# Moving the last edge batch, the lane stitching and the first loads of the output stage ahead of the final group of expert tiles

A Trainium2 kernel in raw Bass, reviewed for correctness before it was run.

## The reference

~~~python
import numpy as np
import jax
import jax.numpy as jnp
def _softmax(x, axis=-1):
    return jax.nn.softmax(x, axis=axis)
def _gelu(x):
    return jax.nn.gelu(x, approximate=True)
def _silu(x):
    return jax.nn.silu(x)
def _sigmoid(x):
    return jax.nn.sigmoid(x)
def _layernorm(x, axis=-1, eps=1e-05):
    m = jnp.mean(x, axis=axis, keepdims=True)
    v = jnp.var(x, axis=axis, keepdims=True)
    return (x - m) / jnp.sqrt(v + eps)
def _scatter_add(tgt, idx, src, axis=0):
    return tgt.at[idx].add(src)
def _segment_sum(src, seg, n):
    return jax.ops.segment_sum(src, seg, n)
kernel_name = 'mk_gps_d1_gnn_r8_88f187'
def setup_inputs(seed: int=0):
    np.random.seed(seed)
    _w = jnp.asarray
    def _rec_inputs():
        import jax
        import jax.numpy as jnp
        _gk = jax.random.key(seed)
        x = -0.0006008 + 1.001 * jax.random.normal(jax.random.fold_in(_gk, 1), (12500, 256), jnp.float32)
        _s = jax.random.randint(jax.random.fold_in(_gk, 2), (100000,), 0, 12500, jnp.int32)
        _d = jax.random.randint(jax.random.fold_in(_gk, 3), (100000,), 0, 12500, jnp.int32)
        _loop = jnp.arange(12500, dtype=jnp.int32)
        src = jnp.concatenate([_s, _d, _loop])
        dst = jnp.concatenate([_d, _s, _loop])
        _o = jnp.argsort(dst, stable=True)
        src = src[_o]
        dst = dst[_o]
        return (x, src, dst)
    x, src, dst = _rec_inputs()
    def _L0_gnn_setup():
        import jax, jax.numpy as jnp
        import numpy as np
        N_NODES = 1250
        N_EDGES = 40000
        D_IN = 256
        D_OUT = 256
        key = jax.random.key(seed)
        k1, k2, k3, k4 = jax.random.split(key, 4)
        x = jax.random.normal(k1, (N_NODES, D_IN), dtype=jnp.float32)
        edge_index = jax.random.randint(k2, (2, N_EDGES), 0, N_NODES, dtype=jnp.int64)
        weight = jax.random.normal(k3, (2 * D_IN, D_OUT), dtype=jnp.float32) / np.sqrt(2 * D_IN)
        bias = jax.random.normal(k4, (D_OUT,), dtype=jnp.float32)
        return {'x': x, 'edge_index': edge_index, 'weight': weight, 'bias': bias}
    _L0_gnn_all = _L0_gnn_setup()
    _L0_gnn_in = {k: v for k, v in _L0_gnn_all.items() if k in ('weight', 'bias')}
    del _L0_gnn_all
    def _L0_mix_setup():
        import jax, jax.numpy as jnp
        import numpy as np
        HEADS = 8
        DIM_HEAD = 64
        EPS = 1e-05
        def _inst_norm_lastdim(t):
            mu = jnp.mean(t, axis=-1, keepdims=True)
            var = jnp.mean(jnp.square(t - mu), axis=-1, keepdims=True)
            return (t - mu) * jax.lax.rsqrt(var + EPS)
        key = jax.random.key(seed)
        k1, k2, k3, k4 = jax.random.split(key, 4)
        b, n, dim = (4, 1024, 256)
        inner = HEADS * DIM_HEAD
        x = jax.random.normal(k1, (b, n, dim), dtype=jnp.float32)
        Wqkv = jax.random.normal(k2, (3 * inner, dim), dtype=jnp.float32) * (1.0 / np.sqrt(dim))
        Wout = jax.random.normal(k3, (dim, inner), dtype=jnp.float32) * (1.0 / np.sqrt(inner))
        bout = jax.random.normal(k4, (dim,), dtype=jnp.float32) * 0.01
        return {'x': x, 'Wqkv': Wqkv, 'Wout': Wout, 'bout': bout}
    _L0_mix_all = _L0_mix_setup()
    _L0_mix_in = {k: v for k, v in _L0_mix_all.items() if k in ('Wqkv', 'Wout', 'bout')}
    del _L0_mix_all
    def _L0_ffn_setup():
        import jax, jax.numpy as jnp
        import numpy as np
        B, N, D = (16, 512, 256)
        NUM_EXPERTS, TOP_K, HEADS = (4, 2, 4)
        N_EDGES = 131072
        LN_EPS = 1e-05
        def _layernorm(x, g, b):
            mu = x.mean(-1, keepdims=True)
            var = ((x - mu) ** 2).mean(-1, keepdims=True)
            return (x - mu) * jax.lax.rsqrt(var + LN_EPS) * g + b
        def _forward(x, edge_index, W_gat, att_src, att_dst, b_gat, ln_gamma, ln_beta, W1, b1, W2, b2):
            Bc, Nc, Dc = x.shape
            M = Bc * Nc
            x_flat = x.reshape(M, Dc)
            h = (x_flat @ W_gat).reshape(M, HEADS, NUM_EXPERTS)
            loops = jnp.arange(M, dtype=edge_index.dtype)
            src = jnp.concatenate([edge_index[0], loops])
            dst = jnp.concatenate([edge_index[1], loops])
            a_src = (h * att_src).sum(-1)
            a_dst = (h * att_dst).sum(-1)
            e = jax.nn.leaky_relu(a_src[src] + a_dst[dst], negative_slope=0.2)
            e_max = jax.ops.segment_max(e, dst, num_segments=M)
            ee = jnp.exp(e - e_max[dst])
            denom = jax.ops.segment_sum(ee, dst, num_segments=M)
            alpha = ee / (denom[dst] + 1e-16)
            msg = h[src] * alpha[:, :, None]
            agg = jax.ops.segment_sum(msg, dst, num_segments=M).reshape(M, HEADS * NUM_EXPERTS) + b_gat
            scores = _layernorm(agg, ln_gamma, ln_beta).reshape(M, HEADS, NUM_EXPERTS).mean(1)
            scores = scores.reshape(Bc, Nc, NUM_EXPERTS)
            topk_s, topk_i = jax.lax.top_k(scores, TOP_K)
            w = jax.nn.softmax(topk_s, axis=-1)
            out = jnp.zeros_like(x)
            for ei in range(NUM_EXPERTS):
                g = jnp.where(topk_i == ei, w, 0.0).sum(-1)
                hh = jax.nn.gelu(x @ W1[ei] + b1[ei], approximate=False)
                out = out + g[..., None] * (hh @ W2[ei] + b2[ei])
            return out
        key = jax.random.key(seed)
        ks = jax.random.split(key, 8)
        s = 0.05
        return {'x': jax.random.normal(ks[0], (B, N, D), jnp.float32), 'W_gat': jax.random.normal(ks[1], (D, HEADS * NUM_EXPERTS), jnp.float32) * s, 'att_src': jax.random.normal(ks[2], (HEADS, NUM_EXPERTS), jnp.float32) * s, 'att_dst': jax.random.normal(ks[3], (HEADS, NUM_EXPERTS), jnp.float32) * s, 'b_gat': jnp.zeros((HEADS * NUM_EXPERTS,), jnp.float32), 'ln_gamma': jnp.ones((HEADS * NUM_EXPERTS,), jnp.float32), 'ln_beta': jnp.zeros((HEADS * NUM_EXPERTS,), jnp.float32), 'W1': jax.random.normal(ks[4], (NUM_EXPERTS, D, 2 * D), jnp.float32) * s, 'b1': jnp.zeros((NUM_EXPERTS, 2 * D), jnp.float32), 'W2': jax.random.normal(ks[5], (NUM_EXPERTS, 2 * D, D), jnp.float32) * s, 'b2': jnp.zeros((NUM_EXPERTS, D), jnp.float32), 'edge_index': jax.random.randint(ks[6], (2, N_EDGES), 0, B * N, jnp.int32)}
    _L0_ffn_all = _L0_ffn_setup()
    _L0_ffn_in = {k: v for k, v in _L0_ffn_all.items() if k in ('W_gat', 'att_src', 'att_dst', 'b_gat', 'ln_gamma', 'ln_beta', 'W1', 'b1', 'W2', 'b2', 'edge_index')}
    del _L0_ffn_all
    return {'x': x, 'src': src, 'dst': dst, 'L0_gnn_weight': _L0_gnn_in['weight'], 'L0_gnn_bias': _L0_gnn_in['bias'], 'L0_mix_Wqkv': _L0_mix_in['Wqkv'], 'L0_mix_Wout': _L0_mix_in['Wout'], 'L0_mix_bout': _L0_mix_in['bout'], 'L0_ffn_W_gat': _L0_ffn_in['W_gat'], 'L0_ffn_att_src': _L0_ffn_in['att_src'], 'L0_ffn_att_dst': _L0_ffn_in['att_dst'], 'L0_ffn_b_gat': _L0_ffn_in['b_gat'], 'L0_ffn_ln_gamma': _L0_ffn_in['ln_gamma'], 'L0_ffn_ln_beta': _L0_ffn_in['ln_beta'], 'L0_ffn_W1': _L0_ffn_in['W1'], 'L0_ffn_b1': _L0_ffn_in['b1'], 'L0_ffn_W2': _L0_ffn_in['W2'], 'L0_ffn_b2': _L0_ffn_in['b2'], 'L0_ffn_edge_index': _L0_ffn_in['edge_index']}
def reference(x, src, dst, L0_gnn_weight, L0_gnn_bias, L0_mix_Wqkv, L0_mix_Wout, L0_mix_bout, L0_ffn_W_gat, L0_ffn_att_src, L0_ffn_att_dst, L0_ffn_b_gat, L0_ffn_ln_gamma, L0_ffn_ln_beta, L0_ffn_W1, L0_ffn_b1, L0_ffn_W2, L0_ffn_b2, L0_ffn_edge_index):
    import jax
    import jax.numpy as jnp
    def _L0_gnn_ref(x, edge_index, weight, bias):
        import jax, jax.numpy as jnp
        import numpy as np
        N_NODES = 1250
        N_EDGES = 40000
        D_IN = 256
        D_OUT = 256
        n = x.shape[0]
        src, dst = (edge_index[0], edge_index[1])
        summed = jax.ops.segment_sum(x[src], dst, num_segments=n)
        deg = jax.ops.segment_sum(jnp.ones_like(src, dtype=x.dtype), dst, num_segments=n)
        agg = summed / jnp.maximum(deg, 1.0)[:, None]
        out = jnp.concatenate([x, agg], axis=-1) @ weight
        out = out / jnp.linalg.norm(out, axis=-1, keepdims=True)
        return out + bias
    def _L0_mix_ref(x, Wqkv, Wout, bout):
        import jax, jax.numpy as jnp
        import numpy as np
        HEADS = 8
        DIM_HEAD = 64
        EPS = 1e-05
        def _inst_norm_lastdim(t):
            mu = jnp.mean(t, axis=-1, keepdims=True)
            var = jnp.mean(jnp.square(t - mu), axis=-1, keepdims=True)
            return (t - mu) * jax.lax.rsqrt(var + EPS)
        b, n, dim = x.shape
        qkv = jnp.einsum('bnc,fc->bnf', x, Wqkv)
        q, k, v = jnp.split(qkv, 3, axis=-1)
        def to_heads(t):
            return t.reshape(b, n, HEADS, DIM_HEAD).transpose(0, 2, 1, 3)
        q, k, v = (to_heads(q), to_heads(k), to_heads(v))
        k = _inst_norm_lastdim(k)
        v = _inst_norm_lastdim(v)
        dots = jnp.einsum('bhnd,bhne->bhde', k, v)
        out = jnp.einsum('bhnd,bhde->bhne', q, dots) / n
        out = out.transpose(0, 2, 1, 3).reshape(b, n, HEADS * DIM_HEAD)
        return jnp.einsum('bnf,cf->bnc', out, Wout) + bout
    def _L0_ffn_ref(x, W_gat, att_src, att_dst, b_gat, ln_gamma, ln_beta, W1, b1, W2, b2, edge_index):
        import jax, jax.numpy as jnp
        import numpy as np
        B, N, D = (16, 512, 256)
        NUM_EXPERTS, TOP_K, HEADS = (4, 2, 4)
        N_EDGES = 131072
        LN_EPS = 1e-05
        def _layernorm(x, g, b):
            mu = x.mean(-1, keepdims=True)
            var = ((x - mu) ** 2).mean(-1, keepdims=True)
            return (x - mu) * jax.lax.rsqrt(var + LN_EPS) * g + b
        def _forward(x, edge_index, W_gat, att_src, att_dst, b_gat, ln_gamma, ln_beta, W1, b1, W2, b2):
            Bc, Nc, Dc = x.shape
            M = Bc * Nc
            x_flat = x.reshape(M, Dc)
            h = (x_flat @ W_gat).reshape(M, HEADS, NUM_EXPERTS)
            loops = jnp.arange(M, dtype=edge_index.dtype)
            src = jnp.concatenate([edge_index[0], loops])
            dst = jnp.concatenate([edge_index[1], loops])
            a_src = (h * att_src).sum(-1)
            a_dst = (h * att_dst).sum(-1)
            e = jax.nn.leaky_relu(a_src[src] + a_dst[dst], negative_slope=0.2)
            e_max = jax.ops.segment_max(e, dst, num_segments=M)
            ee = jnp.exp(e - e_max[dst])
            denom = jax.ops.segment_sum(ee, dst, num_segments=M)
            alpha = ee / (denom[dst] + 1e-16)
            msg = h[src] * alpha[:, :, None]
            agg = jax.ops.segment_sum(msg, dst, num_segments=M).reshape(M, HEADS * NUM_EXPERTS) + b_gat
            scores = _layernorm(agg, ln_gamma, ln_beta).reshape(M, HEADS, NUM_EXPERTS).mean(1)
            scores = scores.reshape(Bc, Nc, NUM_EXPERTS)
            topk_s, topk_i = jax.lax.top_k(scores, TOP_K)
            w = jax.nn.softmax(topk_s, axis=-1)
            out = jnp.zeros_like(x)
            for ei in range(NUM_EXPERTS):
                g = jnp.where(topk_i == ei, w, 0.0).sum(-1)
                hh = jax.nn.gelu(x @ W1[ei] + b1[ei], approximate=False)
                out = out + g[..., None] * (hh @ W2[ei] + b2[ei])
            return out
        return _forward(x, edge_index, W_gat, att_src, att_dst, b_gat, ln_gamma, ln_beta, W1, b1, W2, b2)
    edge_index = jnp.stack([src, dst])
    xn = _layernorm(x, axis=-1)
    x = x + _L0_gnn_ref(xn, edge_index, L0_gnn_weight, L0_gnn_bias) + _L0_mix_ref(xn[None], L0_mix_Wqkv, L0_mix_Wout, L0_mix_bout)[0]
    x = x + _L0_ffn_ref(_layernorm(x, axis=-1)[None], L0_ffn_W_gat, L0_ffn_att_src, L0_ffn_att_dst, L0_ffn_b_gat, L0_ffn_ln_gamma, L0_ffn_ln_beta, L0_ffn_W1, L0_ffn_b1, L0_ffn_W2, L0_ffn_b2, L0_ffn_edge_index)[0]
    return x
_drawn_inputs = setup_inputs
def setup_inputs(seed=0):
    import zlib
    import numpy as np
    out = dict(_drawn_inputs(seed))
    spreads = {'L0_ffn_b_gat': (0.0, 0.1),
     'L0_ffn_ln_gamma': (1.0, 0.2),
     'L0_ffn_ln_beta': (0.0, 0.1),
     'L0_ffn_b1': (0.0, 0.1),
     'L0_ffn_b2': (0.0, 0.1)}
    factors = {'L0_mix_bout': 2.777, 'L0_ffn_att_src': 2.732, 'L0_ffn_att_dst': 5.257}
    for name, (base, spread) in spreads.items():
        noise = np.random.default_rng([zlib.crc32(name.encode()), seed]).standard_normal(out[name].shape)
        drawn = base * np.exp(spread * noise) if base else spread * noise
        out[name] = jnp.asarray(drawn.astype(out[name].dtype))
    for name, factor in factors.items():
        out[name] = (out[name] * factor).astype(out[name].dtype)
    return out
~~~

## The kernel before

This version passed the check below.

Parts that the change does not touch are left out, as marked.

~~~python
import concourse.bass as bass
from concourse import mybir
from contextlib import ExitStack
f32 = mybir.dt.float32
i32 = mybir.dt.int32
bf16 = mybir.dt.bfloat16
ALU = mybir.AluOpType
ACT = mybir.ActivationFunctionType
AX = mybir.AxisListType
N, D = 12500, 256
NP = 125
NT = N // NP
NG = NT // 4
P = 128
EG = 212500
EF = 131072
GC = 1664
GJ = GC // P
FC = EF // P
HEADS, DH = 8, 64
INNER = HEADS * DH
NE = 4
RH = 4
ROW = 28
REC = 24
FAR = 16000.0
NEG = -1.0e30
MAGIC = 12582912.0
EPS = 1e-5
GU = 16
HU = GU // 2
SPANS = GC // GU
QUAD = 4
ID_BITS = 14
ID_MASK = (1 << ID_BITS) - 1
KEY_ONE = 1 << 30
AD_ROWS = EF + N + (P - NP) * NT
RES_ROWS = EF + 1 + P
LEVELS = 17
LANE_LEVELS = 10
W = 64
NB = FC // W
NBUF = 3
SPARE = 5
YR = SPARE + 16
AR = 10
FT = 10
DG = 3
CB = 8
YG = 3
FG = NT // FT
AHEAD = 8
ADS_EARLY = 40
EVEN = 112
NS = 2 * SPANS
MIX_AT = NT + 3
HISTS = FC // 8
POST_AT = 2 * SPANS + 4 - NT
SPANS_AT = SPANS - NT // 2
PLACES_AT = HISTS + 4
LN_TILES = -(-N // P)
LB = 14
LN_BATCHES = LN_TILES // LB
LN_RING = 4
LN_BY_DVE = (1, 3, 5)
LN_BY_POOL = (0, 2, 4)
LN_LEFT = N - (LN_TILES - 1) * P
def walk(eng, last, stages, plain=0):
    on = lambda s: tuple(begin <= s - lag < end for lag, begin, end, _ in stages) + ((s,) if s < plain else ())
    def half(s, i):
        for works, (lag, _, _, emit) in zip(on(s), stages):
# ... lines 72 to 75 left out
    while s < last:
        n = s
        while n + 4 <= last and all(on(n + u) == on(s) for u in range(4)):
            n += 4
        if n - s >= 8:
# ... lines 81 to 83 left out
            s = n
        else:
            for u in range(4):
                half(s + u, 0)
            s += 4
def wait_after(eng, sem, value):
    if not (isinstance(value, int) and value <= 0):
        eng.wait_ge(sem, value)
def repeat(eng, count, body):
# ... lines 93 to 95 left out
def to_all(row):
    return row.broadcast_to([P, row.shape[1]])
def along(a, n):
    return a.rearrange("p (m o) -> p m o", o=1).broadcast_to([a.shape[0], a.shape[1], n])
def row_of(a, n):
    return a.rearrange("(o f) -> o f", o=1).broadcast_to([NP, n])
def swaps_before(level):
    if level <= LANE_LEVELS:
        return 0
    home = LANE_LEVELS * (LANE_LEVELS + 1) // 2
    return home + sum(2 + (m - LANE_LEVELS) + LANE_LEVELS for m in range(LANE_LEVELS + 1, level))
def sort_plan():
    plan, k, trip = [], 0, 0
    for level in range(1, LANE_LEVELS + 1):
        for bit in range(level - 1, -1, -1):
            plan.append(("swap", k, bit, level if bit == level - 1 else 0))
            k += 1
    for level in range(LANE_LEVELS + 1, LEVELS + 1):
        across = level - LANE_LEVELS
        assert k == swaps_before(level)
        for flip, bits in ((across, range(across - 1, -1, -1)), (0, range(LANE_LEVELS - 1, -1, -1))):
            plan.append(("turn", k, trip, flip))
            k, trip = k + 1, trip + 1
            for bit in bits:
                plan.append(("swap", k, bit, 0))
                k += 1
    return plan, k
SORT, SORT_SWAPS = sort_plan()
SORTED_AT = len(SORT)
TURN_BLOCKS = ((0, 3), (3, 6), (6, 8))
def unit_after(b):
    t = int((b + 1) * 6.06 + 5.5)
    t = t if t % 4 < 2 else t + 4 - t % 4
    return min(t, NT)
def build(nc, x, src, dst, gnn_w, gnn_b, wqkv, wkv_t, wout_t, bout, w_gat, att_src, att_dst,
          b_gat, ln_g, ln_b, w1, b1, w2, b2, fedge, out):
    ctx = ExitStack()
    with ctx:
        sb = lambda name, shape, dt=f32: ctx.enter_context(nc.sbuf_tensor(name, shape, dt))
        pb = lambda name, shape, dt=f32: ctx.enter_context(nc.psum_tensor(name, shape, dt))
        sem = lambda name: ctx.enter_context(nc.semaphore(name))
        dram = lambda name, shape, dt=f32: nc.dram_tensor(name, shape, dt, kind="Internal").ap()
        xn_rows = dram("xn_rows", [N, D])
        sum_rows = dram("sum_rows", [2 * N + P, D + 1])
        x1_rows = dram("x1_rows", [NT, P, D])
        route_rows = dram("route_rows", [N, ROW])
        ad_rows = dram("ad_rows", [AD_ROWS, RH])
        rec_rows = dram("rec_rows", [RES_ROWS, REC])
        y_rows = dram("y_rows", [NT, P, NE * D])
        xn_turned = dram("xn_turned", [NT, P, 2 * NP])
        x2_turned = dram("x2_turned", [NT, P, 2 * NP])
        chunk_lo = dram("chunk_lo", [GC, 1])
        chunk_hi = dram("chunk_hi", [GC, 1])
        wide = sb("wide", [P, P + 1])
        ident, from_left = wide[:, 1:P + 1], wide[:, 0:P]
        above = sb("above", [P, P])
        iota_j = sb("iota_j", [P, P])
# ... lines 153 to 180 left out
        PS = [pb(f"PS{k}", [P, 512]) for k in range(8)]
        graph = ExitStack()
        gb = lambda name, shape, dt=f32: graph.enter_context(nc.sbuf_tensor(name, shape, dt))
# ... lines 184 to 198 left out
        flat = setup.enter_context(nc.sbuf_tensor("flat", [P, 18176], f32))[:]
        at = [0]
        def take(cols, dt=f32):
            v = flat[:, at[0]:at[0] + cols]
            at[0] += cols
            assert at[0] <= 18176
            return v if dt == f32 else v.bitcast(dt)
        x_ring = setup.enter_context(nc.sbuf_tensor("x_ring", [P, LN_RING, LB, D], f32))[:]
        junk = lambda j: PS[2 + j // 2][:, j % 2 * D:(j % 2 + 1) * D]
        nm, vs, sd, rs = (setup.enter_context(nc.sbuf_tensor(n, [P, LN_TILES], f32)) for n in ("nm", "vs", "sd", "rs"))
        ln_st = setup.enter_context(nc.sbuf_tensor("ln_st", [P, LB, 6], f32))
        ln_mv = setup.enter_context(nc.sbuf_tensor("ln_mv", [P, LN_BATCHES, LB, 2], f32))
        of_batch = lambda b: slice(b * LB, (b + 1) * LB)
        x_of = lambda b: x_ring[:, b % LN_RING, :, :]
        def ln_rows(a, b):
            m = LB - (b == LN_BATCHES - 1)
            parts = [(a[b * LB * P:(b * LB + m) * P, :].rearrange("(j p) d -> p j d", p=P), x_of(b)[:, 0:m, :])]
            if m < LB:
                parts.append((a[N - LN_LEFT:N, :], x_of(b)[0:LN_LEFT, LB - 1, :]))
            return parts
        loaded_x = lambda b: 16 * (b // LN_RING + 1) + (16 if b == LN_BATCHES - 1 else 0)
        tiles = lambda v: v.rearrange("p (j e) -> p j e", e=P)
        gd_i, gs_i = tiles(take(GC, i32)), tiles(take(GC, i32))
# ... lines 222 to 246 left out
        with nc.Block() as block:
            @block.sync
            def _(sp):
                FULL = EG // (P * P) * P * P
# ... lines 251 to 467 left out
        with ExitStack() as stage, nc.Block() as block:
            one = lambda name, shape, dt=f32: stage.enter_context(nc.sbuf_tensor(name, shape, dt))
            ev = lambda name: stage.enter_context(nc.semaphore(name))
# ... lines 471 to 474 left out
            AGAIN = PS[2]
# ... lines 476 to 525 left out
            def _(pe):
                def add_again(count):
                    with pe.Fori(0, count) as c:
                        with pe.Fori(0, NT) as t:
                            pe.wait_ge(s_ar, c * 16 + 16)
                            pe.wait_ge(s_ao, c * NT + t + 1)
                            nc.tensor.matmul(AGAIN[0:NP, 0:D + 1], again_oh[:], again_row[:], start=True, stop=True).then_inc(s_ap, 1)
                if_any(pe, chunks_again(pe), add_again)
        with ExitStack() as stage, nc.Block() as block:
            one = lambda name, shape, dt=f32: stage.enter_context(nc.sbuf_tensor(name, shape, dt))
            two = lambda name, shape, dt=f32: [one(f"{name}{u}", shape, dt) for u in range(2)]
            ev = lambda name: stage.enter_context(nc.semaphore(name))
# ... lines 538 to 558 left out
            TR = PS[5][:, P:4 * P]
            SUM, XT, CNT, DT, KP, VP = PS[0], PS[1], PS[2], PS[3], PS[4], PS[6:8]
            NUMBERS = PS[5][:, 0:P]
            UP, MP = (PS[4], PS[7]), PS[6]
# ... lines 563 to 612 left out
            def _(sp):
# ... lines 614 to 652 left out
                def store_x1(j, _, u, w):
                    sp.wait_ge(s_x2, j + 3)
                    sp.dma_start(x1_rows[bass.ds(j, 1), :, :].rearrange("o p c -> p (o c)"), x1[u][:]).then_inc(s_x1s[u], 16)
                def store_x2(j, _, u, w):
                    sp.wait_ge(s_x2c, j + 2)
                    sp.dma_start(x2_turned[bass.ds(j, 1), :, :].rearrange("o p c -> p (o c)"), x2_t[u][:]).then_inc(s_x2s[u], 16)
                def store_rt(j, _, u, w):
                    sp.wait_ge(s_hc, j + 2)
                    sp.dma_start(route_rows[bass.ds(j * NP, NP), :], rt[u + 2 * w][:]).then_inc(s_rts[u + 2 * w], 16)
                walk(sp, POST_AT + NT + 7, [
                    (3, 0, NS, store_sums), (0, 0, NT, load), (2, 0, NT, store_turned),
# ... lines 664 to 690 left out
            def _(dve):
# ... lines 692 to 788 left out
                def residual(j, _, u, w):
# ... lines 790 to 793 left out
                    G, MX = GM[u][0:NP, 0:D], GM[u][0:NP, D:2 * D]
# ... lines 795 to 935 left out
            def _(pe):
# ... lines 937 to 998 left out
                def places(_, t, u, w):
# ... lines 1000 to 1003 left out
                    nc.tensor.transpose(CNT[0:NP, P:P + NT], from_s[:], ident[0:NT, 0:NT])
                    nc.tensor.transpose(CNT[0:NP, P + NT:P + 2 * NT], last_s[:], ident[0:NT, 0:NT]).then_inc(s_plp, 1)
                def turn_mean(j, _, u, w):
                    pe.wait_ge(s_mean, j + 1)
# ... lines 1008 to 1053 left out
        with ExitStack() as stage, nc.Block() as block:
            one = lambda name, shape, dt=f32: stage.enter_context(nc.sbuf_tensor(name, shape, dt))
            two = lambda name, shape, dt=f32: [one(f"{name}{u}", shape, dt) for u in range(2)]
            ev = lambda name: stage.enter_context(nc.semaphore(name))
# ... lines 1058 to 1066 left out
            m_run = two("m_run", [P, RH, W + 1])
            z3, dd = one("z3", [P, 3, RH, W]), one("dd", [P, 2, RH, W])
            msg = one("msg", [P, W, 20])
            rec = two("rec", [P, W, REC])
            ends, endt = one("ends", [P, 4, 20]), one("endt", [20, 4, P])
            fm, fx = one("fm", [20, P + 1]), one("fx", [20, P + 1])
            zc, dc = one("zc", [20, 3, P]), one("dc", [20, 2, P])
            back = one("back", [P, 2, 20])
            fix_i, put_i, fix = one("fix_i", [P, 1], i32), one("put_i", [P, 1], i32), one("fix", [P, REC])
            z4, d4 = one("z4", [P, 3, RH]), one("d4", [P, 2, RH])
            own, res = two("own", [NP, FT, ROW]), two("res", [P, FT, REC])
            zf, df = one("zf", [NP, 3, FT, RH]), one("df", [NP, 2, FT, RH])
            q5, q6 = one("q5", [NP, FT, 20]), one("q6", [NP, FT, 20])
            rden, agg, asq = one("rden", [NP, FT, 4]), one("agg", [NP, FT, 16]), one("asq", [NP, FT, 16])
            m4, v4 = one("m4", [NP, FT]), one("v4", [NP, FT])
            sc, sx, gt, eq = one("sc", [NP, FT, 4]), one("sx", [NP, FT, 4]), one("gt", [NP, FT, 4, 4]), one("eq", [NP, FT, 4, 4])
            rank = one("rank", [NP, FT, 4])
            gate = one("gate", [NP, NT, 4])
            spare_y = [one(f"spare_y{q}", [P, NE * D]) for q in range(SPARE)]
            HP, Y = PS[0:4], (PS[4:6], PS[6:8])
            hid_f, ad_f = hid[:].rearrange("p c n -> p (c n)"), ad[:].rearrange("p f h -> p (f h)")
            nb_f = [a[:].rearrange("p c r -> p (c r)") for a in nb]
            cut = lambda a, n, w: [a[:, q * w:(q + 1) * w] for q in range(n)]
            x1_in = cut(hid_f, YR, D)
            y_in = ([a[:] for a in spare_y] + cut(arena, 8, NE * D) + cut(hid_f[:, YR * D:YR * D + 2 * NE * D], 2, NE * D)
                    + [a[:] for a in y_sb] + cut(ad_f, 4, NE * D))
            AT_PE, AT_AD = SPARE, YR - 4
            assert len(y_in) == YR
            acc = cut(nb_f[0][0:NP, :], 5, D) + cut(nb_f[1][0:NP, :], 5, D)
            diag = [a.rearrange("p (e n) -> p e n", e=NE) for a in cut(nb_f[2][0:NP, :], DG, NE * NP)]
            CMB = PS[4:8] + PS[2:4] + PS[0:2]
# ... lines 1098 to 1102 left out
            s_nbf = ev("s_nbf")
            s_dif = ev("s_dif")
            s_ex = ev("s_ex")
            s_rec = ev("s_rec")
            s_recs = [ev(f"s_recs{u}") for u in range(2)]
            s_ends = ev("s_ends")
            s_endt = ev("s_endt")
            s_endd = ev("s_endd")
            s_ende = ev("s_ende")
            s_fix = ev("s_fix")
            s_fixl = ev("s_fixl")
            s_fixs = ev("s_fixs")
            s_own = ev("s_own")
            s_res = [ev(f"s_res{u}") for u in range(2)]
            s_resd = ev("s_resd")
# ... lines 1118 to 1125 left out
            s_y = ev("s_y")
            s_yc = ev("s_yc")
            s_ys = [ev(f"s_ys{u}") for u in range(2)]
            s_yl = [ev(f"s_yl{q}") for q in range(YR // YG)]
            loaded = lambda t: s_yl[t % YR // YG]
            in_group = lambda t: 32 * sum(i % YR // YG == t % YR // YG for i in range(min(NT, (t // YR + 1) * YR)))
            s_acc = ev("s_acc")
            s_gt = ev("s_gt")
            s_diag = ev("s_diag")
            s_cmb = ev("s_cmb")
            s_out = [ev(f"s_out{q}") for q in range(AR // 2)]
            stored = lambda t: s_out[t % AR // 2]
            batches_after = lambda t: [b for b in range(NB) if unit_after(b) == t]
            late = batches_after(NT)
            assert len(late) == 1
            def store_records(eng, b):
                eng.wait_ge(s_rec, b + 1)
                eng.dma_start(rec_rows[0:EF, :].rearrange("(p f) c -> p f c", p=P)[:, b * W:(b + 1) * W, :],
                             rec[b % 2][:]).then_inc(s_recs[b % 2], 16)
            @block.sync
            def _(sp):
                for to, of in ((b1_sb[:], b1), (b2_b[:], row_of(b2.rearrange("e f -> (e f)"), NE * D)), (bg[:], row_of(b_gat, 16)),
                               (lg[:], row_of(ln_g, 16)), (lb[:], row_of(ln_b, 16))):
                    sp.dma_start(to, of).then_inc(s_pl, 16)
                def load_group(g):
                    u = g % 2
                    if g >= 2:
                        sp.wait_ge(s_hp, (g - 1) * 16)
                    for i in range(4):
                        sp.dma_start(x2g[u][:, :, i, :], x2_turned[4 * g + i].rearrange("p (k n) -> p k n", k=2)).then_inc(s_x2l[u], 16)
                load_group(0)
                load_group(1)
                for t in range(NT):
                    sp.wait_ge(s_yc, t + 1)
                    sp.dma_start(y_rows[t], y_sb[t % 2][:]).then_inc(s_ys[t % 2], 16)
                    for b in batches_after(t - 2):
                        store_records(sp, b)
                    if t == 6:
                        sp.wait_ge(s_ads, 16 * NT)
                        sp.dma_start(ad[:], ad_rows[0:EF, :].rearrange("(p f) h -> p f h", p=P)).then_inc(s_adl, 16)
                    if t % 4 == 0 and t // 4 + 2 < NG:
                        load_group(t // 4 + 2)
                def load_own(k):
                    if k:
                        sp.wait_ge(s_own, 16 * k)
                    if k >= 2:
                        sp.wait_ge(s_gt, k - 1)
                    sp.dma_start(own[k % 2][:], route_rows[k * FT * NP:(k + 1) * FT * NP, :].rearrange("(t p) c -> p t c", p=NP)).then_inc(s_own, 16)
                def load_y(t):
                    sp.dma_start(y_in[t % YR], y_rows[t]).then_inc(loaded(t), 16)
                def load_x1(t):
                    sp.dma_start(x1_in[t % YR], x1_rows[t]).then_inc(loaded(t), 16)
                for u in range(2):
                    sp.wait_ge(s_ys[u], 16 * NT // 2)
                for t in range(AT_PE):
                    load_y(t)
                sp.wait_ge(s_y, NT)
                load_own(0)
                for t in range(YR):
                    if t == AT_AD:
                        sp.wait_ge(s_ends, 1)
                    if t == AT_PE:
                        load_own(1)
                    load_x1(t)
                    if t >= AT_PE:
                        load_y(t)
                for t in range(YR, NT):
                    sp.wait_ge(s_acc, t - YR + 1)
                    load_x1(t)
                    load_y(t)
                    if (t - YR) % FT == 0 and (t - YR) // FT + 2 < FG:
                        load_own((t - YR) // FT + 2)
                for q in range(AR // 2):
                    sp.wait_ge(s_out[q], 64 * NT // AR)
            @block.gpsimd
            def _(pool):
                nc.gpsimd.memset(first_e[:], 1.0).then_inc(s_fe, 1)
                pool.wait_ge(s_fe, 1)
                nc.gpsimd.affine_select(out=first_e[:], in_=first_e[:], compare_op=ALU.is_gt, fill=0.0, base=0,
                                        pattern=[[1, 4], [-1, 4]], channel_multiplier=0).then_inc(s_fe, 1)
                for t in range(ADS_EARLY, NT):
                    pool.indirect_dma_start(out=ad_rows, out_offset=bass.IndirectOffsetOnAxis(ap=start_i[:, t:t + 1], axis=0),
                                            in_=ad_all[:, t, :], in_offset=None).then_inc(s_ads, 16)
                pool.indirect_dma_start(out=ad_first[:], out_offset=None, in_=route_rows,
                                        in_offset=bass.IndirectOffsetOnAxis(ap=first_i[:, 0:1], axis=0)).then_inc(s_adf, 16)
                for b in range(NB):
                    if b >= NBUF:
                        pool.wait_ge(s_nbf, b - NBUF + 1)
                    for c in range(W):
                        if b or c >= AHEAD:
                            pool.wait_ge(s_nb[c % AHEAD], (b * W + c) // AHEAD * 16)
                        pool.indirect_dma_start(out=nb[b % NBUF][:, c, :], out_offset=None, in_=route_rows,
                                                in_offset=bass.IndirectOffsetOnAxis(ap=idx[:, b * W + c:b * W + c + 1], axis=0)
                                                ).then_inc(s_nb[c % AHEAD], 16)
                for u in range(2):
                    pool.wait_ge(s_recs[u], 16 * NB // 2)
                pool.wait_ge(s_fix, 1)
                pool.indirect_dma_start(out=fix[:], out_offset=None, in_=rec_rows,
# ... lines 1224 to 1228 left out
                for t in range(NT):
                    k = t // FT
                    if t % FT == 0 and k >= 2:
                        pool.wait_ge(s_gt, k - 1)
                    pool.indirect_dma_start(out=res[k % 2][:, t % FT, :], out_offset=None, in_=rec_rows,
                                            in_offset=bass.IndirectOffsetOnAxis(ap=end_i[:, t:t + 1], axis=0)).then_inc(s_res[k % 2], 16)
            @block.vector
            def _(dve):
# ... lines 1237 to 1240 left out
                def start_ad():
# ... lines 1242 to 1249 left out
                    v.drain()
                def scores(b):
                    at_b = slice(b * W, (b + 1) * W)
                    mr, of = m_run[b % 2], nb[b % NBUF]
# ... lines 1254 to 1269 left out
                    for k in range(2):
                        v.tensor_tensor(dd[:, k, :, :], z3[:, k, :, :], z3[:, 2, :, :], ALU.subtract)
                    v.drain()
                    v.tensor_scalar(dd[:], dd[:], 0.0, None, ALU.min).then_inc(s_dif, 1)
                def records(b):
                    at_b = slice(b * W, (b + 1) * W)
                    mr, of, to = m_run[b % 2], nb[b % NBUF], rec[b % 2]
                    if b >= 2:
                        dve.wait_ge(s_recs[b % 2], (b // 2) * 16)
                    v.tensor_copy(to[:, :, 20:24].rearrange("p c h -> p h c"), mr[:, :, 1:W + 1])
                    dve.wait_ge(s_ex, b + 1)
                    v.tensor_tensor(dd[:, 1, :, :], dd[:, 1, :, :],
                                    keep[:, at_b].rearrange("p (o c) -> p o c", o=1).broadcast_to([P, RH, W]), ALU.mult)
# ... lines 1283 to 1292 left out
                h5 = lambda a: a.rearrange("p (h o) -> p h o", o=1).broadcast_to([P, RH, 5])
                def lane_ends():
                    at_end = rec[(NB - 1) % 2][:, W - 1:W, :]
                    e5 = lambda k: ends[:, k, :].rearrange("p (h e) -> p h e", e=5)
# ... lines 1297 to 1299 left out
                    v.tensor_copy(ends[:, 2:3, :], at_end[:, :, 0:20])
                    v.tensor_copy(ends[:, 3, :], lane[:, 4:5].broadcast_to([P, 20])).then_inc(s_ends, 1)
                    v.tensor_scalar(lane[:, 5:6], lane[:, 5:6], 1.0, None, ALU.subtract)
                    v.tensor_scalar(lane[:, 6:7], iota_p[:], float(EF + 1), None, ALU.add)
# ... lines 1304 to 1312 left out
                    v.tensor_copy(put_i[:], lane[:, 5:6])
                def over_lanes():
                    dve.wait_ge(s_endt, 1)
                    v.tensor_copy(endt[:], HP[0][0:20, :].rearrange("p (k n) -> p k n", k=4))
                    v.drain()
# ... lines 1318 to 1329 left out
                    v.drain()
                    v.tensor_scalar(dc[:], dc[:], 0.0, None, ALU.min).then_inc(s_endd, 1)
                def lane_sums():
                    dve.wait_ge(s_ende, 1)
                    v.tensor_tensor(dc[:, 0, :], dc[:, 0, :], endt[:, 2, :], ALU.mult)
                    v.tensor_tensor(dc[:, 1, :], dc[:, 1, :], endt[:, 3, :], ALU.mult)
                    v.drain()
                    v.tensor_tensor_scan(out=fx[:, 1:P + 1], data0=dc[:, 1, :], data1=dc[:, 0, :], initial=0.0, op0=ALU.mult, op1=ALU.add).then_inc(s_ends, 1)
                def first_maxima():
                    dve.wait_ge(s_endt, 2)
                    v.tensor_copy(back[:], HP[1][:, 0:40].rearrange("p (k c) -> p k c", k=2))
                    v.drain()
# ... lines 1342 to 1354 left out
                    v.tensor_tensor(d4[:], z4[:, 0:2, :], z4[:, 2:3, :].broadcast_to([P, 2, RH]), ALU.subtract).then_inc(s_endd, 1)
                def first_records():
                    dve.wait_ge(s_ende, 2)
                    f5 = fix[:, 0:20].rearrange("p (h e) -> p h e", e=5)
# ... lines 1359 to 1362 left out
                    v.tensor_tensor(fix[:, 0:20], fix[:, 0:20], back[:, 1, :], ALU.add).then_inc(s_fix, 1)
                def weigh(k):
                    ow, rs = own[k % 2], res[k % 2][0:NP, :, :]
                    bc = lambda a: a[:].rearrange("p (o c) -> p o c", o=1).broadcast_to([NP, FT, 16])
                    dve.wait_ge(s_own, 16 * (k + 1))
                    dve.wait_ge(s_res[k % 2], 16 * FT * (k // 2 + 1))
                    v.tensor_tensor(zf[:, 2, :, :], rs[:, :, 20:24], ow[:, :, 20:24], ALU.max)
                    v.tensor_copy(zf[:, 0, :, :], rs[:, :, 20:24])
# ... lines 1371 to 1380 left out
                    dve.wait_ge(s_rese, k + 1)
                    wide5 = lambda a: a.rearrange("p t (h o) -> p t h o", o=1).broadcast_to([NP, FT, RH, 5])
                    v.tensor_tensor(by_head(q5[:]), by_head(rs[:, :, 0:20]), wide5(df[:, 0, :, :]), ALU.mult)
                    v.tensor_tensor(by_head(q6[:]), by_head(ow[:, :, 0:20]), wide5(df[:, 1, :, :]), ALU.mult)
# ... lines 1385 to 1392 left out
                    v.tensor_tensor(agg[:].rearrange("p t (h e) -> p t h e", e=4), h4[:, :, :, 0:4],
                                    rden[:].rearrange("p t (h o) -> p t h o", o=1).broadcast_to([NP, FT, 4, 4]), ALU.mult)
                    v.drain()
                    v.tensor_tensor(agg[:], agg[:], bc(bg), ALU.add)
# ... lines 1397 to 1418 left out
                    v.drain()
                    other = sc[:].rearrange("p t (o j) -> p t o j", o=1).broadcast_to([NP, FT, 4, 4])
                    this = sc[:].rearrange("p t (e o) -> p t e o", o=1).broadcast_to([NP, FT, 4, 4])
                    v.tensor_tensor(gt[:], other, this, ALU.is_gt)
                    v.tensor_tensor(eq[:], other, this, ALU.is_equal)
                    v.tensor_reduce(m4[:], sc[:], AX.X, ALU.max)
                    v.drain()
                    v.tensor_tensor(eq[:].rearrange("p t e j -> p t (e j)"), eq[:].rearrange("p t e j -> p t (e j)"),
                                    first_e[:].rearrange("p (o e) j -> p o (e j)", o=1).broadcast_to([NP, FT, 16]), ALU.mult)
                    v.tensor_tensor(sx[:], sc[:], along(m4[:], 4), ALU.subtract).then_inc(s_sx, 1)
                    v.drain()
# ... lines 1430 to 1439 left out
                    v.drain()
                    v.tensor_tensor(gate[:, k * FT:(k + 1) * FT, :], sx[:], along(m4[:], 4), ALU.mult).then_inc(s_gt, 1)
                    v.drain()
                def add_rows(t):
                    q = t % YR
                    dve.wait_ge(loaded(t), in_group(t))
                    if t >= AR:
                        dve.wait_ge(stored(t), (t // AR) * 64)
                    if t % 2 == 0:
                        dve.wait_ge(s_cmb, t // 2 + 1)
                        v.tensor_tensor(acc[t % AR], CMB[t // 2 % CB][0:NP, 0:D], x1_in[q][0:NP, :], ALU.add).then_inc(s_acc, 1)
                        return
                    for e in range(NE):
                        if e:
                            v.drain()
                        last = v.scalar_tensor_tensor(out=acc[t % AR], in0=y_in[q][0:NP, e * D:(e + 1) * D], scalar=gate[:, t, e:e + 1],
                                                      in1=acc[t % AR] if e else x1_in[q][0:NP, :], op0=ALU.mult, op1=ALU.add)
                    last.then_inc(s_acc, 1)
                for u in range(2):
                    v.memset(y_sb[u][:], 0.0)
                v.drain()
                dve.wait_ge(s_pl, 5 * 16)
                dve.wait_ge(s_fe, 2)
                for t in range(NT):
                    dve.wait_ge(s_y, t + 1)
                    if t >= 2:
                        dve.wait_ge(s_ys[t % 2], (t // 2) * 16)
                    for half in range(2):
                        last = v.tensor_tensor(y_sb[t % 2][0:NP, half * 512:half * 512 + 512], Y[t % 2][half][0:NP, :],
                                               b2_b[:, half * 512:half * 512 + 512], ALU.add)
                    last.then_inc(s_yc, 1)
                    if t == unit_after(0) - 3:
                        start_ad()
                    for b in batches_after(t - 1):
                        records(b)
                    for b in batches_after(t):
                        scores(b)
                for b in late:
                    scores(b)
                    records(b)
                lane_ends()
                over_lanes()
                lane_sums()
                first_maxima()
                first_records()
                weigh(0)
                for k in range(FG):
                    if k + 1 < FG:
                        weigh(k + 1)
                    for t in range(k * FT, (k + 1) * FT):
                        add_rows(t)
            @block.scalar
            def _(act):
                a = nc.scalar.activation
                def store_out(t):
                    act.wait_ge(s_acc, t + 1)
                    for lo, hi in ((0, EVEN), (EVEN, NP)):
                        act.dma_start(out[t * NP + lo:t * NP + hi, :], acc[t % AR][lo:hi, :]).then_inc(stored(t), 16)
                act.wait_ge(s_pl, 5 * 16)
                for g in range(NG):
                    for c in range(16):
                        act.wait_ge(s_hp, g * 16 + c + 1)
                        if g:
                            act.wait_ge(s_y, g * 4)
                        a(hid[:, c, :], HP[c % 4][:, 0:4 * NP], ACT.Gelu, bias=b1_sb[:, c:c + 1]).then_inc(s_hid, 1)
                    for j in range(4):
                        for b in batches_after(4 * g + j):
                            act.wait_ge(s_dif, b + 1)
                            a(dd[:], dd[:], ACT.Exp).then_inc(s_ex, 1)
                for b in late:
                    act.wait_ge(s_dif, b + 1)
                    a(dd[:], dd[:], ACT.Exp).then_inc(s_ex, 1)
                    store_records(act, b)
                act.wait_ge(s_endd, 1)
                a(dc[:], dc[:], ACT.Exp).then_inc(s_ende, 1)
                act.wait_ge(s_endd, 2)
                a(d4[:], d4[:], ACT.Exp).then_inc(s_ende, 1)
                for k in range(FG):
                    act.wait_ge(s_resd, k + 1)
                    a(df[:], df[:], ACT.Exp).then_inc(s_rese, 1)
                    act.wait_ge(s_var, k + 1)
                    a(v4[:], v4[:], ACT.Sqrt, bias=eps_c[0:NP, :], scale=1.0 / 16).then_inc(s_rt, 1)
                    act.wait_ge(s_sx, k + 1)
                    a(sx[:], sx[:], ACT.Exp).then_inc(s_sxe, 1)
                    for t in range(k * FT, (k + 1) * FT):
                        if t == k * FT:
                            act.wait_ge(s_gt, k + 1)
                        if t % 2 == 0:
                            if t // 2 >= DG:
                                act.wait_ge(s_cmb, t // 2 - DG + 1)
                            for e in range(NE):
                                last = a(diag[t // 2 % DG][:, e, :], ident[0:NP, 0:NP], ACT.Copy, scale=gate[:, t, e:e + 1])
                            last.then_inc(s_diag, 1)
                        if t >= FT:
                            store_out(t - FT)
                for t in range(NT - FT, NT):
                    store_out(t)
            @block.tensor
            def _(pe):
                mm = nc.tensor.matmul
                def group(g, u, pair):
                    pe.wait_ge(s_x2l[u], pair * 64 + 64)
                    for c in range(16):
                        e = c // 4
                        wait_after(pe, s_hid, g * 16 + (c - 3))
                        for k in range(2):
                            last = mm(HP[c % 4][:, 0:4 * NP], w1_sb[:, k, e, (c % 4) * P:(c % 4 + 1) * P],
                                      x2g[u][:, k, :, :].rearrange("p j n -> p (j n)"), start=k == 0, stop=k == 1)
                        last.then_inc(s_hp, 1)
                    pe.wait_ge(s_hid, g * 16 + 16)
                    for j in range(4):
                        wait_after(pe, s_yc, g * 4 + (j - 1))
                        for e in range(NE):
                            for k in range(4):
                                last = mm(Y[j % 2][e // 2][0:NP, (e % 2) * D:(e % 2 + 1) * D], hid[:, 4 * e + k, j * NP:(j + 1) * NP],
                                          w2_sb[:, e, k, :], start=k == 0, stop=k == 3)
                        last.then_inc(s_y, 1)
                for g in range(2):
                    group(g, g, 0)
                with pe.Fori(0, (NG - 5) // 2) as i:
                    for u in range(2):
                        group(i * 2 + (2 + u), u, i + 1)
                for g in range(NG - 3, NG):
                    group(g, g % 2, g // 2)
                pe.wait_ge(s_ends, 1)
                for k in range(4):
                    last = nc.tensor.transpose(HP[0][0:20, k * P:(k + 1) * P], ends[:, k, :], ident)
                last.then_inc(s_endt, 1)
                pe.wait_ge(s_ends, 2)
                nc.tensor.transpose(HP[1][:, 0:20], fm[:, 0:P], ident[0:20, 0:20])
                nc.tensor.transpose(HP[1][:, 20:40], fx[:, 0:P], ident[0:20, 0:20]).then_inc(s_endt, 1)
                for t in range(0, NT, 2):
                    pe.wait_ge(loaded(t), in_group(t))
                    pe.wait_ge(s_diag, t // 2 + 1)
                    if t // 2 >= CB:
                        pe.wait_ge(s_acc, t - 2 * CB + 1)
                    for e in range(NE):
                        last = mm(CMB[t // 2 % CB][0:NP, 0:D], diag[t // 2 % DG][:, e, :], y_in[t % YR][0:NP, e * D:(e + 1) * D], start=e == 0, stop=e == NE - 1)
                    last.then_inc(s_cmb, 1)
_INS = ["x", "src", "dst", "L0_gnn_weight", "L0_gnn_bias", "L0_mix_Wqkv", "kv_turned", "out_turned", "L0_mix_bout",
        "L0_ffn_W_gat", "L0_ffn_att_src", "L0_ffn_att_dst", "L0_ffn_b_gat", "L0_ffn_ln_gamma", "L0_ffn_ln_beta",
        "L0_ffn_W1", "b1_cols", "L0_ffn_W2", "L0_ffn_b2", "L0_ffn_edge_index"]
def kernel(**inputs):
    import numpy as np
    import concourse.bacc as bacc
    from concourse.bass_utils import run_bass_kernel_spmd
    given = {k: np.asarray(v) for k, v in inputs.items()}
    given["kv_turned"] = given["L0_mix_Wqkv"][INNER:].T
    given["out_turned"] = given["L0_mix_Wout"].T
    given["b1_cols"] = given["L0_ffn_b1"].reshape(NE * 4, P).T
    nc = bacc.Bacc("TRN2", target_bir_lowering=False, num_devices=1)
    arrays, args = {}, []
    for name in _INS:
        a = np.ascontiguousarray(given[name])
        arrays[f"in_{name}"] = a
        args.append(nc.dram_tensor(f"in_{name}", a.shape, mybir.dt.from_np(a.dtype), kind="ExternalInput").ap())
    args.append(nc.dram_tensor("out", (N, D), f32, kind="ExternalOutput").ap())
    build(nc, *args)
    r = run_bass_kernel_spmd(nc, [arrays], core_ids=[0])
    return r.results[0]["out"]
~~~

## The change

The final stage overlaps the expert matmuls with sixteen batches of attention records over the sorted edges. This version runs the last batch, the stitching across lanes and the first `weigh` before or inside the last group of four tiles, so that this serial tail hides behind the remaining matmuls. A new constant `LANES_AT = NT - 4` sets the point. `unit_after` caps the earlier batches so that they finish first, and the matching waits, stores, transposes and Exp calls move with it on the sync, vector, scalar and tensor queues.

~~~diff
--- before.py
+++ after.py
@@ -122,12 +122,13 @@
     return plan, k
 SORT, SORT_SWAPS = sort_plan()
 SORTED_AT = len(SORT)
 TURN_BLOCKS = ((0, 3), (3, 6), (6, 8))
+LANES_AT = NT - 4
 def unit_after(b):
     t = int((b + 1) * 6.06 + 5.5)
     t = t if t % 4 < 2 else t + 4 - t % 4
-    return min(t, NT)
+    return NT if b == NB - 1 else min(t, LANES_AT - 4)
 def build(nc, x, src, dst, gnn_w, gnn_b, wqkv, wkv_t, wout_t, bout, w_gat, att_src, att_dst,
           b_gat, ln_g, ln_b, w1, b1, w2, b2, fedge, out):
     ctx = ExitStack()
     with ctx:
@@ -1152,8 +1153,18 @@
                     if g >= 2:
                         sp.wait_ge(s_hp, (g - 1) * 16)
                     for i in range(4):
                         sp.dma_start(x2g[u][:, :, i, :], x2_turned[4 * g + i].rearrange("p (k n) -> p k n", k=2)).then_inc(s_x2l[u], 16)
+                def load_own(k):
+                    if k:
+                        sp.wait_ge(s_own, 16 * k)
+                    if k >= 2:
+                        sp.wait_ge(s_gt, k - 1)
+                    sp.dma_start(own[k % 2][:], route_rows[k * FT * NP:(k + 1) * FT * NP, :].rearrange("(t p) c -> p t c", p=NP)).then_inc(s_own, 16)
+                def load_y(t):
+                    sp.dma_start(y_in[t % YR], y_rows[t]).then_inc(loaded(t), 16)
+                def load_x1(t):
+                    sp.dma_start(x1_in[t % YR], x1_rows[t]).then_inc(loaded(t), 16)
                 load_group(0)
                 load_group(1)
                 for t in range(NT):
                     sp.wait_ge(s_yc, t + 1)
@@ -1164,24 +1175,17 @@
                         sp.wait_ge(s_ads, 16 * NT)
                         sp.dma_start(ad[:], ad_rows[0:EF, :].rearrange("(p f) h -> p f h", p=P)).then_inc(s_adl, 16)
                     if t % 4 == 0 and t // 4 + 2 < NG:
                         load_group(t // 4 + 2)
-                def load_own(k):
-                    if k:
-                        sp.wait_ge(s_own, 16 * k)
-                    if k >= 2:
-                        sp.wait_ge(s_gt, k - 1)
-                    sp.dma_start(own[k % 2][:], route_rows[k * FT * NP:(k + 1) * FT * NP, :].rearrange("(t p) c -> p t c", p=NP)).then_inc(s_own, 16)
-                def load_y(t):
-                    sp.dma_start(y_in[t % YR], y_rows[t]).then_inc(loaded(t), 16)
-                def load_x1(t):
-                    sp.dma_start(x1_in[t % YR], x1_rows[t]).then_inc(loaded(t), 16)
+                    if t == LANES_AT - 1:
+                        for b in late:
+                            store_records(sp, b)
+                        load_own(0)
+                        for i in range(AT_PE):
+                            load_y(i)
                 for u in range(2):
                     sp.wait_ge(s_ys[u], 16 * NT // 2)
-                for t in range(AT_PE):
-                    load_y(t)
                 sp.wait_ge(s_y, NT)
-                load_own(0)
                 for t in range(YR):
                     if t == AT_AD:
                         sp.wait_ge(s_ends, 1)
                     if t == AT_PE:
@@ -1473,17 +1477,19 @@
                     for b in batches_after(t - 1):
                         records(b)
                     for b in batches_after(t):
                         scores(b)
-                for b in late:
-                    scores(b)
-                    records(b)
-                lane_ends()
-                over_lanes()
-                lane_sums()
-                first_maxima()
-                first_records()
-                weigh(0)
+                    if t == LANES_AT - 1:
+                        for b in late:
+                            scores(b)
+                            records(b)
+                        lane_ends()
+                        over_lanes()
+                        lane_sums()
+                        first_maxima()
+                        first_records()
+                    if t == NT - 3:
+                        weigh(0)
                 for k in range(FG):
                     if k + 1 < FG:
                         weigh(k + 1)
                     for t in range(k * FT, (k + 1) * FT):
@@ -1496,8 +1502,12 @@
                     for lo, hi in ((0, EVEN), (EVEN, NP)):
                         act.dma_start(out[t * NP + lo:t * NP + hi, :], acc[t % AR][lo:hi, :]).then_inc(stored(t), 16)
                 act.wait_ge(s_pl, 5 * 16)
                 for g in range(NG):
+                    if 4 * g == LANES_AT:
+                        for b in late:
+                            act.wait_ge(s_dif, b + 1)
+                            a(dd[:], dd[:], ACT.Exp).then_inc(s_ex, 1)
                     for c in range(16):
                         act.wait_ge(s_hp, g * 16 + c + 1)
                         if g:
                             act.wait_ge(s_y, g * 4)
@@ -1505,12 +1515,8 @@
                     for j in range(4):
                         for b in batches_after(4 * g + j):
                             act.wait_ge(s_dif, b + 1)
                             a(dd[:], dd[:], ACT.Exp).then_inc(s_ex, 1)
-                for b in late:
-                    act.wait_ge(s_dif, b + 1)
-                    a(dd[:], dd[:], ACT.Exp).then_inc(s_ex, 1)
-                    store_records(act, b)
                 act.wait_ge(s_endd, 1)
                 a(dc[:], dc[:], ACT.Exp).then_inc(s_ende, 1)
                 act.wait_ge(s_endd, 2)
                 a(d4[:], d4[:], ACT.Exp).then_inc(s_ende, 1)
@@ -1536,8 +1542,16 @@
                     store_out(t)
             @block.tensor
             def _(pe):
                 mm = nc.tensor.matmul
+                def turn_ends():
+                    pe.wait_ge(s_ends, 1)
+                    for k in range(4):
+                        last = nc.tensor.transpose(HP[0][0:20, k * P:(k + 1) * P], ends[:, k, :], ident)
+                    last.then_inc(s_endt, 1)
+                    pe.wait_ge(s_ends, 2)
+                    nc.tensor.transpose(HP[1][:, 0:20], fm[:, 0:P], ident[0:20, 0:20])
+                    nc.tensor.transpose(HP[1][:, 20:40], fx[:, 0:P], ident[0:20, 0:20]).then_inc(s_endt, 1)
                 def group(g, u, pair):
                     pe.wait_ge(s_x2l[u], pair * 64 + 64)
                     for c in range(16):
                         e = c // 4
@@ -1546,8 +1560,10 @@
                             last = mm(HP[c % 4][:, 0:4 * NP], w1_sb[:, k, e, (c % 4) * P:(c % 4 + 1) * P],
                                       x2g[u][:, k, :, :].rearrange("p j n -> p (j n)"), start=k == 0, stop=k == 1)
                         last.then_inc(s_hp, 1)
                     pe.wait_ge(s_hid, g * 16 + 16)
+                    if isinstance(g, int) and 4 * g == LANES_AT:
+                        turn_ends()
                     for j in range(4):
                         wait_after(pe, s_yc, g * 4 + (j - 1))
                         for e in range(NE):
                             for k in range(4):
@@ -1560,15 +1576,9 @@
                     for u in range(2):
                         group(i * 2 + (2 + u), u, i + 1)
                 for g in range(NG - 3, NG):
                     group(g, g % 2, g // 2)
-                pe.wait_ge(s_ends, 1)
-                for k in range(4):
-                    last = nc.tensor.transpose(HP[0][0:20, k * P:(k + 1) * P], ends[:, k, :], ident)
-                last.then_inc(s_endt, 1)
-                pe.wait_ge(s_ends, 2)
-                nc.tensor.transpose(HP[1][:, 0:20], fm[:, 0:P], ident[0:20, 0:20])
-                nc.tensor.transpose(HP[1][:, 20:40], fx[:, 0:P], ident[0:20, 0:20]).then_inc(s_endt, 1)
+                pe.wait_ge(s_yc, NT)
                 for t in range(0, NT, 2):
                     pe.wait_ge(loaded(t), in_group(t))
                     pe.wait_ge(s_diag, t // 2 + 1)
                     if t // 2 >= CB:
~~~

## The check

The check is the build for the chip, then a run in the instruction-level simulator with its race detector on. The run must end, and the outputs must be finite and agree with the reference within bounds. The ways it can end:

A. it passes
B. a data race: two accesses to the same memory (SBUF, PSUM or DRAM) that nothing orders, a PSUM bank conflict among them
C. a semaphore race: a wait that different increments can meet, or an increment or clear that is not ordered with a wait and can change what the wait sees
D. deadlock or hang: instructions wait on each other for ever, whether the build finds the cycle, the simulator stops, or the run times out
E. NaN or inf turns up in an output or on the way
F. wrong values: finite, but they differ from the reference by more than the check allows
G. a read of memory that was never written or still holds another tile's data, or an access out of bounds
H. the build refuses the kernel: no space, an operand or instruction that the hardware rules do not allow, or a check of the builder such as low-precision accumulation
I. the chip stops the program with an error

## The review, before the run

**Batch schedule and `dd`: least trusted.** `NT` = 100, `NB` = 16 and `LANES_AT` = 96, so the new cap `LANES_AT - 4` is 92.

- Batch 12: 84.28 gives 84.
- Batch 13: 90.34 gives 90, rounded up to 92.
- Batch 14: 96.4 gives 96, now capped to 92.
- Batch 15: `NT`.

So `batches_after(92)` is `[13, 14]`. In the version before, every unit held at most one batch. `assert len(late) == 1` looks only at unit 100.

On the vector queue, unit 92 runs `for b in batches_after(t): scores(b)`, that is `scores(13)` and then `scores(14)`. `records(13)` and `records(14)` both come in unit 93. `m_run`, `rec` and `nb` rotate by batch, but `dd = ... one("dd", [P, 2, RH, W])` is a single buffer.

- `scores(13)` ends with `v.tensor_scalar(dd[:], dd[:], 0.0, None, ALU.min).then_inc(s_dif, 1)`, so `s_dif` = 14.
- The scalar engine passes `act.wait_ge(s_dif, b + 1)` at 14 and runs `a(dd[:], dd[:], ACT.Exp)` in place.
- `scores(14)` writes `dd[:, k, :, :]` again. No visible wait on `s_ex` lies between. Previously `dve.wait_ge(s_ex, b + 1)` in `records(b)`, run before `scores(b + 1)`, gave that order.

The Exp for batch 13 and the vector writes for batch 14 are therefore unordered.

There is a second pair. `records(13)` needs only `s_ex` >= 14 and then rewrites `dd[:, 1, :, :]`. The Exp for batch 14 needs only `s_dif` >= 15, so it may run over the same bytes.

An `s_ex` wait in the elided lines of `scores` would not close the second pair. Even with lucky timing, `records(13)` would consume batch 14's factors and `records(14)` would multiply by `keep` a second time. The race detector should report `dd` first.

**Deadlock.** None found.
- The gather of batch 14 needs `s_nbf` >= 12 and that of batch 15 needs 13. Both are met by earlier records, if `records` is what increments it.
- `records(15)` needs `s_recs[1]` >= 112. That is seven stores, the last being batch 13, which sync issues at t = 94 after `s_yc` >= 95.
- The Exp for batch 15 sits before group 24's Gelu calls. `scores(15)` needs only tile 95, which is in group 23.
- `turn_ends` waits for `s_hid` >= 400, and the Gelu calls need `s_y` >= 96 and `s_hp` up to 400, which PE raises before `turn_ends`.
- `lane_sums` needs `s_ende` 1, which the scalar engine reaches after those Gelu calls. PE's wait for `s_ends` 2 follows from `lane_sums`.

**PSUM.** `turn_ends` writes `HP[0]` and `HP[1]` after all sixteen Gelu reads have completed. `Y` lies in banks 4 to 7, so it is separate. `CMB` reuses banks 4 to 7 first, and `pe.wait_ge(s_yc, NT)` orders it behind the vector reads. Banks 0 and 1 were read before `s_yc` reaches 100. Safe.

**Early `load_y`.** `s_yc` >= 96 implies that the vector engine waited for 47 stores on each `s_ys`. Tiles 0 to 4 are therefore in DRAM, and their targets are the unaliased `spare_y` buffers. Safe.

**`load_own(0)`.** `own` is a buffer of its own and `route_rows` comes from the stage before. `weigh(0)` waits for `s_own` 16 and `s_res[0]` 160. Safe.

**Aliases.** `hid` and the arena are refilled only after `sp.wait_ge(s_y, NT)`. `y_sb` is refilled after all `s_ys`, and `ad` after `s_ends`. `diag` lies over `nb[2]`, last used by batch 14, and is written only after `s_gt`. Safe.

**Counts.** `s_rec` ends at 16 and `s_recs` at 128 each. Sync now stores batch 15, the scalar engine's copy is removed, and batches 13 and 14 are stored at t = 94. The `loaded(t)` totals are unchanged. Shapes and dtypes do not change.

Chances: A 4%, B 80%, C 2%, D 3%, E 1%, F 8%, G 1%, H 1%, I 0%.

Forecast: B.

## The result

The version failed with a data race.

~~~text
RaceCondition: Single-core race (core 0)
WRITE(dd) without proper synchronization with prior op WRITE(dd) which is Activation instruction #1625, but this WRITE is only synchronized with Activation instructions through #1624.
Prior Instruction I-27204 : ACT Activation wait:S[s_dif]>=14 out=[dt.float32@dd_set:[[512, 128], [1, 512]]] in=[dt.float32@dd_set:[[512, 128], [1, 512]], 0, 1, 0] func=ActivationFunctionType.Exp  update:S[s_ex]++1
Current Instruction I-24437 : DVE TensorTensor out=[dt.float32@dd_set:[[512, 128], [1, 256]]] in=[dt.float32@z3_set:[[768, 128], [1, 256]], dt.float32@z3_set+512:[[768, 128], [1, 256]]] op=AluOpType.subtract 
~~~

## The repair

A later version passed the same check. Against the failing version:

~~~diff
--- before.py
+++ after.py
@@ -121,19 +121,19 @@
                 k += 1
     return plan, k
 SORT, SORT_SWAPS = sort_plan()
 SORTED_AT = len(SORT)
 TURN_BLOCKS = ((0, 3), (3, 6), (6, 8))
 LANES_AT = NT - 4
 def unit_after(b):
     t = int((b + 1) * 6.06 + 5.5)
     t = t if t % 4 < 2 else t + 4 - t % 4
-    return NT if b == NB - 1 else min(t, LANES_AT - 4)
+    return NT if b == NB - 1 else min(t, LANES_AT - 3)
 def build(nc, x, src, dst, gnn_w, gnn_b, wqkv, wkv_t, wout_t, bout, w_gat, att_src, att_dst,
           b_gat, ln_g, ln_b, w1, b1, w2, b2, fedge, out):
     ctx = ExitStack()
     with ctx:
         sb = lambda name, shape, dt=f32: ctx.enter_context(nc.sbuf_tensor(name, shape, dt))
         pb = lambda name, shape, dt=f32: ctx.enter_context(nc.psum_tensor(name, shape, dt))
         sem = lambda name: ctx.enter_context(nc.semaphore(name))
         dram = lambda name, shape, dt=f32: nc.dram_tensor(name, shape, dt, kind="Internal").ap()
         xn_rows = dram("xn_rows", [N, D])
~~~

## Why

**The fault.** The changed line `return NT if b == NB - 1 else min(t, LANES_AT - 4)` puts two batches on one unit. `NT` is 100, so `LANES_AT` is 96 and the cap is 92.

- Batch 13: `int(14 * 6.06 + 5.5)` is 90, rounded up to 92.
- Batch 14: `int(15 * 6.06 + 5.5)` is 96, cut to 92.

`batches_after(92)` is therefore `[13, 14]`. The loop `for b in batches_after(t): scores(b)` runs both scores at t = 92. Both `records` calls wait until t = 93, through `batches_after(t - 1)`.

`dd` is allocated with `one(...)`, so all batches share it. The protocol on it is a strict alternation. `scores(b)` fills it and raises `s_dif`; the scalar engine runs `a(dd[:], dd[:], ACT.Exp).then_inc(s_ex, 1)`; `records(b)` executes `dve.wait_ge(s_ex, b + 1)` and uses it. Within one group of four tiles, the next batch is held off from `dd` because `records(b)` stands before `scores(b + 1)` on the vector queue. With two batches on one unit, `scores(14)` stands before `records(13)`, and that order is gone.

**The message.** The prior instruction is the Exp that waits for `s_dif` >= 14, which is the Exp of batch 13. The current instruction subtracts `z3` at offset 512 from `z3` at offset 0 and writes 256 elements per partition. That is the k = 0 trip of `v.tensor_tensor(dd[:, k, :, :], z3[:, k, :, :], z3[:, 2, :, :], ALU.subtract)`, since `RH * W` is 256. It belongs to `scores(14)`: any later scores stand behind `records(13)`, which waits for `s_ex` >= 14.

The tool says the write is ordered only through #1624. This agrees with the code. At t = 92 the vector engine waits for `s_y` >= 93, and PE raises that only after `s_hid` >= 384, the last Gelu of group 23. The Exp of batch 13 is the next activation on the scalar queue.

**The repair.** The one changed line, `min(t, LANES_AT - 3)`, caps at 93. Batch 13 stays at 92 and batch 14 moves to 93. At t = 93 the vector queue runs `records(13)` first and `scores(14)` second, so the wait for `s_ex` >= 14 again precedes the rewrite of `dd`. `records(14)` follows at t = 94, ahead of the late batch at t = 95.

This is a cure, since it also restores the data. Under the cap of 92, `scores(14)` stands before `records(13)` and writes both halves of `dd`, so even with the Exp of batch 13 finished in time, `records(13)` would have read what batch 14 had left in `dd` instead of batch 13's factors.

**What has nothing to do with it.** The rest of the change is kept whole in the version that passed: `turn_ends`, the early `load_own(0)` and `load_y`, the moved store of the late batch, the moved Exp, the early `weigh(0)` and `pe.wait_ge(s_yc, NT)`.

**Not settled.** Only the first pair is reported. By the code, `records(13)` rewriting `dd[:, 1, :, :]` was also unordered against the Exp of batch 14. No run shows that pair alone, nor the values the failing version would have produced.

## On a chip

Yes by the code: `scores(14)` replaces the contents of `dd` before `records(13)` uses them, so the records of batch 13 would be wrong even with favourable timing, and an Exp that ran late would act on the next batch's data. The Trainium skill's architecture page says that engines run in parallel and synchronise only through semaphores, so nothing on the chip would restore the missing order. Not run on a chip.

## The review in hindsight

The review was right. The deciding step was evaluating `unit_after` for the last batches, which gave "`batches_after(92)` is `[13, 14]`", and then asking which buffers rotate by batch. `m_run`, `rec` and `nb` do; `dd` does not.

It also saw why the builder's own guard did not help: the assertion on `late` looks only at unit 100. It named the right earlier edge, `dve.wait_ge(s_ex, b + 1)` in `records(b)`. The tool's pair, the Exp of batch 13 against the first `dd` write of `scores(14)`, is the first pair it listed.

The lines of `scores` left out could have held a wait on `s_ex`. The review met that doubt with a second pair that such a wait could not close, and with the argument that the values would be wrong in any case. Its clearances of the deadlock, PSUM, early-load and alias questions are consistent with the repaired version passing with all that code unchanged.

## What to carry to other kernels

When a cap or a rounding changes in a schedule, evaluate it for every item and look for two items that now share one slot. For each buffer in the slot's work, ask whether it rotates per item or is single. A single buffer handed between two engines may be protected only by one item's consumer standing before the next item's producer in the program, and running all producers before all consumers in a slot removes that protection.
